# A change to a kernel

A Trainium2 kernel in raw Bass. Each change is traced through the code before it is run; then its result is given, and at the end why.

## The inputs

From the reference program:

~~~python
kernel_name = 'mk_decoder_preln_d2_seqx_r8_f08f6e'
~~~

The reference program's inputs, by name, type and shape:

~~~text
x: float32 [8, 128, 128]
ctx_768: float32 [8, 77, 96]
L0_attn_Wq: float32 [128, 1024]
L0_attn_Wkv: float32 [128, 2048]
L0_attn_Wo: float32 [1024, 128]
L0_attn_bo: float32 [128]
L0_attn_rel_emb: float32 [32, 16]
L0_xattn_Wq: float32 [128, 128]
L0_xattn_bq: float32 [128]
L0_xattn_Wk: float32 [96, 128]
L0_xattn_bk: float32 [128]
L0_xattn_Wv: float32 [96, 128]
L0_xattn_bv: float32 [128]
L0_xattn_Wo: float32 [128, 128]
L0_xattn_bo: float32 [128]
L0_ffn_gate_w: float32 [16, 128]
L0_ffn_expert_bias: float32 [16]
L0_ffn_w_gate: float32 [16, 128, 128]
L0_ffn_w_up: float32 [16, 128, 128]
L0_ffn_w_down: float32 [16, 128, 128]
L0_ffn_shared_gate_w: float32 [128, 128]
L0_ffn_shared_up_w: float32 [128, 128]
L0_ffn_shared_down_w: float32 [128, 128]
L1_attn_Wqkv: float32 [128, 384]
L1_attn_bqkv: float32 [384]
L1_attn_Wout: float32 [128, 128]
L1_attn_bout: float32 [128]
L1_attn_gamma: float32 [128]
L1_attn_beta: float32 [128]
L1_attn_W1: float32 [128, 512]
L1_attn_b1: float32 [512]
L1_attn_W2: float32 [512, 128]
L1_attn_b2: float32 [128]
L1_xattn_Wq: float32 [128, 128]
L1_xattn_bq: float32 [128]
L1_xattn_Wk: float32 [96, 128]
L1_xattn_bk: float32 [128]
L1_xattn_Wv: float32 [96, 128]
L1_xattn_bv: float32 [128]
L1_xattn_Wo: float32 [128, 128]
L1_xattn_bo: float32 [128]
L1_ffn_Wg: float32 [128, 8]
L1_ffn_W1: float32 [8, 128, 512]
L1_ffn_b1: float32 [8, 512]
L1_ffn_W2: float32 [8, 512, 128]
L1_ffn_b2: float32 [8, 128]
~~~

## The kernel

This version passes the check below. Parts that the changes do not touch are left out, as marked.

~~~python
from contextlib import ExitStack
import numpy as np
import concourse.bass as bass
from concourse import mybir
F32 = mybir.dt.float32
BF16 = mybir.dt.bfloat16
F32R = mybir.dt.float32r
ALU = mybir.AluOpType
ACT = mybir.ActivationFunctionType
AX = mybir.AxisListType.X
P = 128
B = 8
T = B * P
# ... lines 14 to 19 left out
CKV = 96
# ... lines 21 to 30 left out
NG = 4
# ... lines 32 to 36 left out
def free(ap, dims):
    return bass.AP(tensor=ap.tensor, offset=ap.offset, ap=[list(ap.ap[0])] + [list(d) for d in dims])
# ... lines 39 to 42 left out
    for _, rows, h0, nh in BLOCKS:
# ... lines 44 to 60 left out
        pick[[e, 32 + e, 64 + e], e, :] = 1.0
    earlier = (np.arange(P)[:, None] < np.arange(P)[None, :]).astype(np.float32)
    rank = np.broadcast_to(np.arange(E1, 0, -1, dtype=np.float32), (P, E1))
    in_group = (head[:, None] % HG == np.arange(HG)[None, :]).astype(np.float32)
    wide = np.concatenate([np.eye(P, dtype=np.float32), earlier, head_of, own, rank, in_group], 1)
    return np.ascontiguousarray(wide), hot, pick.reshape(CKV, E0 * P)
def program(nc, a, out, scratch, spread0, kstack):
    ctx = ExitStack()
    def tools(stack, tag):
        def sb(name, shape, dt=F32):
            return stack.enter_context(nc.sbuf_tensor(f"{tag}{name}", shape, dt))
        def ps(name, shape=(P, 512), dt=F32):
            return stack.enter_context(nc.psum_tensor(f"{tag}{name}", list(shape), dt))
        def sem(name):
            return stack.enter_context(nc.semaphore(f"{tag}{name}"))
        return sb, ps, sem
    def early_sems(tag, names):
        return {n: nc.alloc_semaphore(f"{tag}{n}") for n in names}
    sb, _, gsem = tools(ctx, "")
    x_all = sb("x_all", [P, B, P])
    xn_all = sb("xn_all", [P, B, P])
    xnT_all = sb("xnT_all", [P, T])
    consts = sb("consts", [P, 2 * P + 2 * H + E1 + HG])
    ident = consts[:, 0:P]
    earlier_f = consts[:, P:2 * P]
    head_of = consts[:, 2 * P:2 * P + H]
    own = consts[:, 2 * P + H:2 * P + 2 * H]
    rank = consts[:, 2 * P + 2 * H:2 * P + 2 * H + E1]
    head_in_group = consts[:, 2 * P + 2 * H + E1:]
    rows = sb("rows", [P, 8, P])
    bo_a0, bo_x0, bout_a1, b2_a1, gamma, beta, bo_x1 = (rows[:, k, :] for k in range(7))
    cols = sb("cols", [P, 16])
    ctx_kT = [sb(f"ctx_kT{l}", [P, B, NKV]) for l in range(2)]
    vx = [sb(f"vx{l}", [NKV, B, H, VW]) for l in range(2)]
# ... lines 95 to 114 left out
    stats_done, mv_done, rstd_done, normed, turn_done, copied = (
        gsem(s) for s in ("ln_stats", "ln_mv", "ln_rstd", "ln_normed", "ln_turned", "ln_copied"))
    norms = [0]
# ... lines 118 to 121 left out
    HB = B // 2
    def norm_vector(dve, n):
        for h in range(2):
            half = slice(HB * h, HB * h + HB)
            for b in range(HB * h, HB * h + HB):
                dve.bn_stats(stats[:, b, :], x_all[:, b, :]).then_inc(stats_done, 1)
            for b in range(HB * h, HB * h + HB):
                dve.wait_ge(stats_done, B * n + b + 1)
                dve.bn_aggr(mv[:, b, :], stats[:, b, :]).then_inc(mv_done, 1)
            dve.wait_ge(mv_done, (B + 2) * n + (HB + 1) * h + HB)
            dve.tensor_scalar(var[:, half], mv[:, half, 1], LN_EPS, None, ALU.add).then_inc(mv_done, 1)
        for b in range(B):
            dve.wait_ge(rstd_done, 2 * n + b // HB + 1)
            dve.tensor_scalar(xn_all[:, b, :], x_all[:, b, :], mv[:, b, 0:1], rstd[:, b:b + 1],
                              ALU.subtract, ALU.mult).then_inc(normed, 1)
    def norm_gpsimd(pool, n):
        for h in range(2):
# ... lines 139 to 156 stand in the diff
            if loads is not None:
                @block.sync
                def _(sp):
                    loads(sp)
            @block.vector
            def _(dve):
                norm_vector(dve, n)
            @block.gpsimd
            def _(pool):
                norm_gpsimd(pool, n)
            @block.tensor
            def _(pe):
                norm_tensor(pe, n, turned)
            @block.scalar
            def _(act):
                norm_scalar(act, n, turned)
    def setup_and_bias(bias0, w0):
        wq, wkv, wo = w0
        with ExitStack() as st:
            sb, ps, sem = tools(st, "su_")
            bv = [sb(f"bv{l}", [NKV, P]) for l in range(2)]
            hot = sb("hot", [32, 2 * P])
            rel = sb("rel", [32, H])
            relT = sb("relT", [H, 2 * P])
            reversed0 = sb("reversed0", [P, H, P])
            ctxT = sb("ctxT", [CKV, B * NKV])
            wk = sb("wk", [CKV, 2, P])
            wv = sb("wv", [CKV, 2 * P])
            p_rel = ps("p_rel", (H, 2 * P))
            p_k = [ps(f"p_k{j}") for j in range(4)]
            p_v = [ps(f"p_v{j}", (NKV, 2, 2 * P)) for j in range(2)]
            ld_rel, ld_ctx, ld_x, ld_bias, ld_bv = (sem(n) for n in ("ld_rel", "ld_ctx", "ld_x", "ld_bias", "ld_bv"))
            rel_mm, rel_out, rel_dram, bias_out = (sem(n) for n in ("rel_mm", "rel_out", "rel_dram", "bias_out"))
            k_mm, k_out, v_mm, v_out, ones_set, eps_set = (
                sem(n) for n in ("k_mm", "k_out", "v_mm", "v_out", "ones_set", "eps_set"))
            block = st.enter_context(nc.Block())
# ... lines 193 to 221 left out
            def _(act):
                act.dma_start(ctxT[:, :], a["ctxT"]).then_inc(ld_ctx, 16)
                for l, tag in ((0, "L0_xattn_"), (1, "L1_xattn_")):
                    act.dma_start(wk[:, l, :], a[tag + "Wk"]).then_inc(ld_ctx, 16)
                    act.dma_start(wv[:, P * l:P * l + P], a[tag + "Wv"]).then_inc(ld_ctx, 16)
                act.dma_start(consts[:, :], a["consts"]).then_inc(ld_ctx, 16)
                act.dma_start(cols[:, :], a["cols"]).then_inc(ld_ctx, 16)
                act.wait_ge(rel_mm, 1)
                act.activation(relT[:, :], p_rel[:, :], ACT.Copy).then_inc(rel_out, 1)
                act.wait_ge(ld_ctx, 16 * 7)
                for l in range(2):
                    for j in range(2):
                        act.wait_ge(k_mm, 2 * l + j + 1)
                        act.activation(ctx_kT[l][:, 4 * j:4 * j + 4, :], p_k[2 * l + j][:, 0:4 * NKV], ACT.Identity,
                                       bias=cols[:, 3 * l + 1:3 * l + 2]).then_inc(k_out, 1)
# ... lines 237 to 243 stand in the diff
                pe.matmul(p_rel[:, :], rel[:, :], hot[:, :], start=True, stop=True).then_inc(rel_mm, 1)
                pe.wait_ge(ld_ctx, 16 * 7)
                for l in range(2):
                    for j in range(2):
                        pe.matmul(p_k[2 * l + j][:, 0:4 * NKV], wk[:, l, :], ctxT[:, 4 * NKV * j:4 * NKV * (j + 1)],
                                  start=True, stop=True).then_inc(k_mm, 1)
                for b in range(B):
                    if b >= 4 and b % 2 == 0:
                        pe.wait_ge(v_out, b - 2)
# ... lines 253 to 259 stand in the diff
                    dve.memset(vx[l][:, :, :, DH], 1.0).then_inc(ones_set, 1)
                dve.wait_ge(ld_x, 16)
                norm_vector(dve, 0)
                dve.wait_ge(ld_bv, 32)
                for c in range(PAIRS):
                    dve.wait_ge(v_mm, 2 * c + 2)
                    for l in range(2):
                        src = p_v[c % 2][:, :, P * l:P * l + P].rearrange("p b (h d) -> p b h d", d=DH)
                        dve.tensor_tensor(vx[l][:, 2 * c:2 * c + 2, :, 0:DH], src,
                                          free(bv[l][:, :], [[0, 2], [DH, H], [1, DH]]), ALU.add).then_inc(v_out, 1)
            @block.gpsimd
            def _(pool):
                pool.memset(eps_pow[:, :], -0.5).then_inc(eps_set, 1)
                pool.wait_ge(eps_set, 1)
                norm_gpsimd(pool, 0)
    def attention0(bias0, w0):
        wq, wkv, wo = w0
        SC = float(DH0) ** -0.5
        G = 2 * H // NG
        with ExitStack() as st:
            sb, ps, sem = tools(st, "a0_")
            xs = sb("xs", [P, PT2])
            qz = sb("qz", [P, 2, NG, PT2])
            kT = sb("kT", [P, 2, 2, PT2])
            v = sb("v", [P, 2, 2, NG, DH0 + 1])
            s = [sb(f"s{j}", [P, NG, P]) for j in range(2)]
            p = [sb(f"p{j}", [P, NG, P]) for j in range(2)]
            pT = [sb(f"pT{j}", [P, NG, P]) for j in range(2)]
            m = sb("m", [P, 2, NG])
            r = sb("r", [P, 2, NG])
            o = sb("o", [P, 2, H * DH0])
            oT = sb("oT", [P, 2, 8, P])
            y = sb("y", [P, 2, P])
            pick_f = sb("pick_f", [CKV, E0 * P])
            raw = [sb(f"raw{j}", [P, 3 * P]) for j in range(2)]
            one = sb("one", [P, 1])
            k_hi, k_lo = (sb(n, [P, B * NKV], F32R) for n in ("k_hi", "k_lo"))
            blk = [sb(n, [P, B, HG * NKV], F32R) for n in ("blk_hi", "blk_lo")]
            fb = [ps(f"fill{j}") for j in range(2)]
            sbk = [ps(f"score{j}", (P, NG, P)) for j in range(2)]
            tb = [ps(f"turn{j}", (P, NG, P)) for j in range(2)]
            ob = [ps(f"pv{j}", (P, NG, P)) for j in range(2)]
            names = ("xs_ready", "zeros_set", "fill_done", "fill_out", "scores_done", "biased", "max_done", "shifted",
                     "exp_done", "turn_done", "turned_out", "pv_done", "recip_done", "normed", "oT_done", "oT_act",
                     "oT_dve", "y_done", "y_free", "k_split", "blk_hi_done", "blk_lo_done",
                     "blk_stored", "ld", "cast", "one_set", "landed0", "landed1")
            S = early_sems("a0_", names)
            block = st.enter_context(nc.Block())
            FILLS = 3 * H // NG
            def fills_out(k):
                return k + 1 + (k // 3 + 1)
            def all_pairs(engine, body):
                body(None, False)
                with engine.Fori(0, PAIRS - 1, 1) as i:
                    body(i, False)
                body(PAIRS - 1, True)
            @block.tensor
            def _(pe):
                pe.wait_ge(ld_w, 32)
                def body(i, last):
                    def fill(k):
                        hg, what = divmod(k, 3)
                        hg %= 4
                        if k >= 2:
                            pe.wait_ge(S["fill_out"], (16 * i if i is not None else 0) + fills_out(k - 2))
# ... lines 325 to 336 left out
                    if i is None:
# ... lines 338 to 342 left out
                    for n in range(G + 2):
# ... lines 344 to 355 left out
                        if 1 <= n <= G:
# ... lines 357 to 360 left out
                            for h in range(NG):
                                mm = pe.transpose(tb[g % 2][:, h, :], p[g % 2][:, h, :], ident)
# ... lines 363 to 367 left out
                        if n >= 2:
# ... lines 369 to 372 left out
                            if g >= 2:
                                pe.wait_ge(S["normed"], G * i + g - 1)
# ... lines 375 to 385 left out
                    pe.wait_ge(S["normed"], G * (i + 1))
# ... lines 387 to 404 left out
            def _(act):
                def body(i, last):
                    def fill_out(k):
                        hg, what = divmod(k, 3)
                        act.wait_ge(S["fill_done"], (FILLS * i if i is not None else 0) + k + 1)
                        bank = fb[k % 2][:, :].rearrange("p (j t) -> p j t", j=2)
                        if what == 0:
                            if hg >= 2:
                                act.wait_ge(S["scores_done"], G * i + 2 * hg - 2)
                            for half in range(2):
                                at = slice(64 * half, 64 * half + 64)
                                act.activation(qz[at, hg % 2, half:NG:2, :], bank[at, :, :],
                                               ACT.Copy).then_inc(S["fill_out"], 1)
                        elif what == 1:
                            act.activation(kT[:, hg % 2, :, :], bank, ACT.Copy).then_inc(S["fill_out"], 1)
                        else:
                            if hg >= 2:
                                act.wait_ge(S["pv_done"], G * i + 2 * hg - 2)
                            act.activation(v[:, hg % 2, :, :, 0:DH0], bank.rearrange("p j (h d) -> p j h d", d=DH0),
                                           ACT.Copy).then_inc(S["fill_out"], 1)
                    if i is None:
                        act.activation(xs[:, :], xnT_all[:, 0:PT2], ACT.Copy).then_inc(S["xs_ready"], 1)
# ... lines 427 to 430 left out
                    for n in range(G + 1):
# ... lines 432 to 434 left out
                        if n >= 1:
# ... lines 436 to 439 left out
                            act.activation(pT[g % 2][:, :, :], tb[g % 2][:, :, :], ACT.Copy).then_inc(S["turned_out"], 1)
# ... lines 441 to 447 left out
                        if n == 6 and not last:
                            act.activation(xs[:, :], xnT_all[:, bass.ds(PT2 * i + PT2, PT2)],
                                           ACT.Copy).then_inc(S["xs_ready"], 1)
# ... lines 451 to 455 left out
                    for b in range(2):
                        act.wait_ge(S["oT_done"], 4 * i + 2 * b + 1)
                        act.activation(oT[:, b, 0:4, :], fb[0][:, :], ACT.Copy).then_inc(S["oT_act"], 1)
                all_pairs(act, body)
            @block.vector
            def _(dve):
# ... lines 462 to 464 left out
                with dve.Fori(0, PAIRS, 1) as i:
                    for n in range(G + 2):
                        if n < G:
# ... lines 468 to 472 left out
                            dve.scalar_tensor_tensor(out=s[k][:, :, :], in0=sbk[k][:, :, :], scalar=SC,
                                                     in1=bias0[:, NG * hg:NG * hg + NG, :], op0=ALU.mult,
# ... lines 475 to 480 left out
                        if n >= 2:
# ... lines 482 to 487 left out
                            dve.tensor_tensor(dst, ob[g % 2][:, :, 0:DH0], free(r[:, g % 2, :], [[1, NG], [0, DH0]]),
                                              ALU.mult).then_inc(S["normed"], 1)
# ... lines 490 to 527 left out
            def _(pool):
# ... lines 529 to 542 left out
                        for b in range(B):
                            pool.tensor_tensor(blk[which][:, b, :].rearrange("p (h k) -> p h k", h=HG),
                                               free(src[:, NKV * b:NKV * b + NKV].bitcast(F32), [[0, HG], [1, NKV]]),
                                               free(head_in_group, [[1, HG], [0, NKV]]),
                                               ALU.mult).then_inc(S[done], 1)
                pool.memset(ones[:, :], 1.0).then_inc(S["cast"], 1)
                pool.tensor_copy(earlier[:, :], earlier_f).then_inc(S["cast"], 1)
                pool.tensor_copy(ident_bf[:, :], ident).then_inc(S["cast"], 1)
                pool.wait_ge(S["ld"], 80)
                pool.tensor_copy(pick[:, :, :].rearrange("p e m -> p (e m)"), pick_f[:, :]).then_inc(S["cast"], 1)
                for e in range(E0 + 1):
                    hi, lo = (k[:, e, :, :].rearrange("p k m -> p (k m)") for k in (we_hi, we_lo))
                    pool.wait_ge(S[f"landed{e % 2}"], 16 * (e // 2 + 1))
                    pool.tensor_tensor(hi, raw[e % 2][:, :], free(one[:, :], [[0, 3 * P]]), ALU.mult).then_inc(we_split, 1)
                    pool.wait_ge(we_split, 2 * e + 1)
                    pool.tensor_tensor(lo, raw[e % 2][:, :], hi.bitcast(F32), ALU.subtract).then_inc(we_split, 1)
        return S
    def cross_attention(l, loads=None):
        SC = float(DH) ** -0.5
        STEPS = 2 * B
        SLOTS = B + 2
        KEYS = 4
        bo = (bo_x0, bo_x1)[l]
        with ExitStack() as st:
            sb, ps, sem = tools(st, f"x{l}_")
            q_hi, q_lo = (sb(n, [P, T], F32R) for n in ("q_hi", "q_lo"))
            qs = sb("qs", [CKV, 4, T], F32R)
            ks = [sb(f"ks{j}", [CKV, 4, HG * NKV], F32R) for j in range(KEYS)]
            s = [sb(f"s{j}", [P, 2, HG, NKV]) for j in range(2)]
            p = [sb(f"p{j}", [P, 2, HG, NKV]) for j in range(2)]
            pT = [sb(f"pT{j}", [NKV, 2, HG * P]) for j in range(2)]
            m = [sb(f"m{j}", [P, 2, HG]) for j in range(2)]
            oS = [sb(f"oS{j}", [P, 4 * P]) for j in range(2)]
            r = sb("r", [P, H])
            o = [sb(f"o{j}", [P, P]) for j in range(2)]
            oT = [sb(f"oT{j}", [P, P]) for j in range(2)]
            sbk = [ps(f"score{j}", (P, 2, 512)) for j in range(2)]
            tb = ps("turn", (P, 2, 512))
# ... lines 581 to 586 stand in the diff
                     "y_done", "with_bias", "x_out", "stats_done", "aggr_done", "var_done", "rstd_done", "xn_done",
                     "xT_out", "pv_zeroed", "q_hi_out", "q_lo_out") + tuple(
                         f"qs_landed{j}" for j in range(4)) + tuple(f"ks_landed{j}" for j in range(KEYS))
            if not xsem:
                xsem.update({n: gsem("x_" + n) for n in names})
            S = xsem
            one_layer = {"q_done": 2, "q_hi_out": 2, "q_lo_out": 2, "with_bias": 1, "pv_zeroed": 1, "slot_done": SLOTS}
            one_layer |= {n: STEPS for n in ("scores_done", "scores_read", "max_done", "shifted", "exp_done",
                                             "turn_done", "turned_out", "pv_done")}
            one_layer |= {f"qs_landed{j}": 16 * 6 for j in range(4)}
            one_layer |= {f"ks_landed{j}": 16 * (B // KEYS) for j in range(KEYS)}
            since = {n: l * one_layer.get(n, B) for n in names}
            bank_read = "scores_read" if l == 0 else "shifted"
            block = st.enter_context(nc.Block())
# ... lines 601 to 606 left out
            def _(sp):
# ... lines 608 to 614 left out
                        for part, (src, out) in enumerate(((q_hi, "q_hi_out"), (q_hi, "q_hi_out"), (q_lo, "q_lo_out"))):
                            sp.wait_ge(S[out], since[out] + j + 1)
                            for g in (2 * pair, 2 * pair + 1):
                                sp.dma_start(qs[32 * part:32 * part + 32, g, half].bitcast(F32),
                                             src[32 * g:32 * g + 32, half].bitcast(F32)).then_inc(landed, 16)
                    if j == 0:
                        for b in range(1, KEYS):
                            keys(b)
                if loads is not None:
                    loads(sp)
                for b in range(KEYS, B):
                    sp.wait_ge(S["scores_done"], since["scores_done"] + 2 * (b - KEYS) + 2)
                    keys(b)
# ... lines 628 to 633 stand in the diff
                pe.wait_ge(S["q_lo_out"], since["q_lo_out"] + 2)
                pe.wait_ge(S["pv_zeroed"], since["pv_zeroed"] + 1)
                for n in range(2 * SLOTS + 5):
                    b = batch_at(n, 7)
                    if b is not None:
                        pe.wait_ge(S["oT_out"], since["oT_out"] + b + 1)
                        if n >= STEPS:
                            pe.wait_ge(S["shifted"], since["shifted"] + STEPS)
                        else:
                            pe.wait_ge(S[bank_read], since[bank_read] + n - 1)
                        if b >= 1:
                            pe.wait_ge(S["x_out"], since["x_out"] + b)
                        pe.matmul(sbk[n % 2][:, 0, SPARE:SPARE + P], oT[b % 2][:, :], wox[l][:, :], start=True,
# ... lines 647 to 662 left out
                    if not odd and 0 <= k < SLOTS:
                        if k < B:
                            pe.wait_ge(S["normed"], since["normed"] + k + 1)
# ... lines 666 to 686 left out
                    if 0 <= k < STEPS:
# ... lines 688 to 690 left out
                        for u in range(2):
                            for j in range(HG):
                                mm = pe.transpose(tb[0:NKV, u, P * j:P * j + P], p[k % 2][:, u, j, :], ident)
                        mm.then_inc(S["turn_done"], 1)
                    b = batch_at(n, 4)
                    if b is not None:
                        pe.wait_ge(S["o_out"], since["o_out"] + b + 1)
                        if b >= 1:
                            pe.wait_ge(S["oT_out"], since["oT_out"] + b)
                        if b >= 3:
                            pe.wait_ge(S["xT_out"], since["xT_out"] + b - 2)
                        for hg in range(4):
                            mm = pe.transpose(bk[:, P * hg:P * hg + P], oS[b % 2][:, P * hg:P * hg + P], ident)
                        mm.then_inc(S["back_done"], 1)
            @block.scalar
# ... lines 706 to 711 stand in the diff
                for n in range(2 * SLOTS + 5):
                    k, odd = divmod(n - 6, 2)
                    if not odd and 0 <= k < SLOTS:
                        act.wait_ge(S["slot_done"], since["slot_done"] + k + 1)
                        if k < B:
                            if k >= 2:
                                act.wait_ge(S["y_done"], since["y_done"] + k - 1)
                            act.activation(oT[k % 2][:, :], bk[:, 0:P], ACT.Copy).then_inc(S["oT_out"], 1)
                        if k >= 2:
                            act.activation(xnT_all[:, P * (k - 2):P * (k - 1)], bk[:, P:2 * P],
                                           ACT.Copy).then_inc(S["xT_out"], 1)
                    b = batch_at(n, 3)
                    if b is not None:
                        act.wait_ge(S["pv_done"], since["pv_done"] + 2 * b + 2)
                        if b >= 2:
                            act.wait_ge(S["back_done"], since["back_done"] + b - 1)
                        act.activation(oS[b % 2][:, :], ob[:, :], ACT.Copy).then_inc(S["o_out"], 1)
                    k = n - 1
                    if 0 <= k < STEPS:
                        act.wait_ge(S["turn_done"], since["turn_done"] + k + 1)
                        if k >= 2:
                            act.wait_ge(S["pv_done"], since["pv_done"] + k - 1)
                        act.activation(pT[k % 2][:, :, :], tb[0:NKV, :, :], ACT.Copy).then_inc(S["turned_out"], 1)
                    if n < STEPS:
                        act.wait_ge(S["shifted"], since["shifted"] + n + 1)
                        if n >= 2:
                            act.wait_ge(S["turn_done"], since["turn_done"] + n - 1)
                        act.activation(p[n % 2][:, :, :, :], s[n % 2][:, :, :, :], ACT.Exp,
# ... lines 740 to 745 stand in the diff
                    dve.wait_ge(S["q_hi_out"], since["q_hi_out"] + j + 1)
                    dve.scalar_tensor_tensor(out=q_lo[:, half], in0=sbk[j][:, 0, :], scalar=cols[:, 3 * l:3 * l + 1],
                                             in1=q_hi[:, half].bitcast(F32), op0=ALU.add,
                                             op1=ALU.subtract).then_inc(S["q_lo_out"], 1)
                for n in range(2 * B + 8):
                    maxima = free(m[n % 2][:, 0, 0:1], [[HG, 2], [1, HG], [0, NKV]])
                    if n < STEPS:
                        dve.wait_ge(S["scores_done"], since["scores_done"] + n + 1)
                        if n >= 2:
                            dve.wait_ge(S["exp_done"], since["exp_done"] + n - 1)
                        if l == 0:
                            dve.tensor_scalar(s[n % 2][:, :, :, :], scores(n), CLAMP / SC, -CLAMP / SC, ALU.min,
# ... lines 758 to 761 left out
                    if b is not None:
# ... lines 763 to 767 left out
                    if b is not None:
# ... lines 769 to 779 left out
                    if b is not None:
                        dve.wait_ge(S["stats_done"], since["stats_done"] + b + 1)
                        dve.bn_aggr(mv[:, b, :], stats[:, b, :]).then_inc(S["aggr_done"], 1)
                        dve.wait_ge(S["aggr_done"], since["aggr_done"] + b + 1)
                        dve.tensor_scalar(var[:, b:b + 1], mv[:, b, 1:2], LN_EPS, None,
                                          ALU.add).then_inc(S["var_done"], 1)
                    b = batch_at(n, 5)
                    if b is not None:
                        dve.wait_ge(S["back_done"], since["back_done"] + b + 1)
                        dve.reciprocal(r[:, :], back[:, :, DH]).then_inc(S["recip_done"], 1)
                        dve.wait_ge(S["recip_done"], since["recip_done"] + b + 1)
                        if b >= 2:
                            dve.wait_ge(S["slot_done"], since["slot_done"] + b - 1)
                        dve.tensor_tensor(o[b % 2][:, :].rearrange("p (h d) -> p h d", d=DH), back[:, :, 0:DH],
# ... lines 794 to 799 stand in the diff
                    maxima = free(m[n % 2][:, 0, 0:1], [[HG, 2], [1, HG], [0, NKV]])
                    if l == 0 and n < STEPS:
                        pool.wait_ge(S["max_done"], since["max_done"] + n + 1)
                        pool.tensor_tensor(s[n % 2][:, :, :, :], s[n % 2][:, :, :, :], maxima,
                                           ALU.subtract).then_inc(S["shifted"], 1)
                    b = batch_at(n, 8)
                    if b is not None:
                        pool.wait_ge(S["var_done"], since["var_done"] + b + 1)
                        pool.tensor_tensor(rstd[:, b:b + 1], var[:, b:b + 1], eps_pow[:, b:b + 1],
                                           ALU.pow).then_inc(S["rstd_done"], 1)
                        pool.wait_ge(S["rstd_done"], since["rstd_done"] + b + 1)
                        pool.tensor_scalar(xn_all[:, b, :], x_all[:, b, :], mv[:, b, 0:1], rstd[:, b:b + 1],
                                           ALU.subtract, ALU.mult).then_inc(S["xn_done"], 1)
    def store():
        with ExitStack() as st:
            _, _, sem = tools(st, "st_")
            stored = sem("stored")
            block = st.enter_context(nc.Block())
            @block.sync
            def _(sp):
                sp.dma_start(out.rearrange("b t d -> t b d"), x_all[:, :, :]).then_inc(stored, 16)
                sp.wait_ge(stored, 16)
    with ctx:
        with ExitStack() as early:
            sb0, _, _ = tools(early, "w0_")
            bias0 = sb0("bias", [P, H, P])
# ... lines 826 to 836 stand in the diff
    left, n = comb, before
    for k in range(3):
        part = parts[:, :, 32 * k:32 * k + experts]
        dve.tensor_copy(part, left).then_inc(split, 1)
        n += 1
        dve.wait_ge(split, n)
        if k < 2:
            dve.tensor_tensor(rest[:, :, 0:experts], left, part, ALU.subtract).then_inc(split, 1)
            n += 1
            dve.wait_ge(split, n)
            left = rest[:, :, 0:experts]
def mixture0(nc, tools, spread, x_all, xnT_all, consts, tables, w_hi, w_lo, w_split):
    ident = consts[:, 0:P]
    _, _, _, _, gate_w, ebias, _, _, _, routing = tables
    HALF = T // 2
    HB = B // 2
# ... lines 853 to 859 left out
    with ExitStack() as st:
        sb, ps, sem = tools(st, "e0_")
# ... lines 862 to 871 left out
        gb = [ps(f"gate{j}") for j in range(2)]
        ub = [ps(f"up{j}") for j in range(3)]
        yb = [ps(f"y{j}") for j in range(2)]
        rb = ps("route")
# ... lines 876 to 878 left out
        S = {n: sem(n) for n in names} | routing
        block = st.enter_context(nc.Block())
# ... lines 881 to 899 left out
        def _(pe):
# ... lines 901 to 935 left out
            for b in range(B):
                mm = pe.matmul(logits[:, b, :], xnT_all[:, P * b:P * b + P], gate_w[:, :], start=True, stop=True)
# ... lines 938 to 952 left out
        def _(act):
            def high_part(u):
# ... lines 955 to 957 left out
                act.activation(h_hi[u % 2][:, :], h[u % 2][:, :], ACT.Copy).then_inc(S["hi_done"], 1)
            def combine_out(half):
                part = slice(HALF * half, HALF * half + HALF)
                act.wait_ge(S["wT_turned"], half + 1)
                act.activation(wT[:, part], rb[0:E0, :], ACT.Copy).then_inc(S["wT_ready"], 1)
            def y_out(half):
                act.wait_ge(S["y_done"], LAST_OF[half] + 1)
                act.activation(yT[half][:, :], yb[half][:, :], ACT.Copy).then_inc(S["yT_out"], 1)
            act.wait_ge(S["logits_done"], 1)
            act.activation(scores[:, :, :], logits, ACT.Sigmoid).then_inc(S["scored"], 1)
            for half in range(2):
                part = slice(HALF * half, HALF * half + HALF)
                act.activation(x_hi[:, part], xnT_all[:, part], ACT.Copy).then_inc(S["x_hi_done"], 1)
# ... lines 971 to 996 left out
        def _(dve):
            for half in range(2):
                part = slice(HALF * half, HALF * half + HALF)
                dve.wait_ge(S["x_hi_done"], half + 1)
                dve.tensor_tensor(x_lo[:, part], xnT_all[:, part], x_hi[:, part].bitcast(F32),
# ... lines 1002 to 1008 left out
            def route(half):
                mine = range(HB * half, HB * half + HB)
                at = slice(HB * half, HB * half + HB)
                own_values(dve.tensor_tensor(sel[:, at, :], scores[:, at, :], free(ebias[:, :], [[0, HB], [1, E0]]), ALU.add))
                own_values(*[dve.max(best[:, b, :], sel[:, b, :]) for b in mine])
                own_values(*[dve.match_replace(left[:, b, :], best[:, b, :], sel[:, b, :], LOWEST) for b in mine])
# ... lines 1015 to 1021 left out
            def values(u):
                dve.wait_ge(S["up_done"], u + 1)
                if u >= 2:
                    dve.wait_ge(S["lo_done"], u - 1)
                if u < ROUTED:
                    dve.wait_ge(S["gated"], u + 1)
                    by = g[u % 2]
                else:
                    dve.wait_ge(S["weighted"], routed(u) + 1)
                    by = gc[routed(u) % 2]
                dve.tensor_tensor(h[u % 2][:, :], ub[u % 3][:, :], by[:, :], ALU.mult).then_inc(S["made"], 1)
# ... lines 1033 to 1044 left out
            for u in range(N):
                values(u)
# ... lines 1047 to 1052 left out
def attention1(nc, a, tools, layer_norm, x_all, xn_all, xnT_all, consts, rows, cols, eps_pow):
# ... lines 1054 to 1070 left out
    HB = B // 2
# ... lines 1072 to 1076 left out
    with ExitStack() as top:
        sb, _, top_sem = tools(top, "a1_")
# ... lines 1079 to 1110 left out
        layer_norm("n3_", loads)
        with ExitStack() as st:
            _, ps, sem = tools(st, "b1_")
            sbk = [ps(f"score{j}") for j in range(4)]
            tb = [ps(f"turn{j}", (P, 4, P)) for j in range(2)]
            pv = [ps(f"pv{j}") for j in range(2)]
            ob = [k[:, 0:H * (DH + 1)].rearrange("p (h d) -> p h d", h=H) for k in pv]
            names = ("vm_set", "xk_ready", "qk_done", "qk_out", "q_ready", "v_done", "v_out", "kb_done", "scores_done",
                     "max_done", "shifted", "exp_done", "turn_done", "turned_out", "pv_done", "recip_done", "normed",
                     "oT_done", "oT_out", "y_done", "step", "var_ready", "rstd_ready", "h_ready", "hT_done", "hT_out",
                     "up_done", "relu_done", "down_done")
            S = {n: sem(n) for n in names}
            block = st.enter_context(nc.Block())
# ... lines 1124 to 1131 left out
            def _(pe):
                pe.wait_ge(ld, 64)
                for h in range(2):
                    for j in (1, 0):
                        pe.matmul(sbk[2 * h + j][:, :], wqkv[:, P * j:P * j + P], xnT_all[:, HT * h:HT * h + HT],
                                  start=True, stop=True).then_inc(S["qk_done"], 1)
                for h in range(2):
                    pe.wait_ge(S["xk_ready"], 4 * h + 4)
                    for b in range(HB * h, HB * h + HB):
                        for row, h0, nh, reps, _, keys, at in VALUES:
                            lhs = xnT_all[:, P * b:P * b + P] if at is None else xk[:, b, at:at + reps * keys]
                            mm = pe.matmul(tb[h][row:row + reps * keys, b % HB, DH * h0:DH * (h0 + nh)], lhs,
                                           wqkv[:, 2 * P + DH * h0:2 * P + DH * (h0 + nh)], start=True, stop=True)
                    mm.then_inc(S["v_done"], 1)
                def body(i, first, steps):
                    last = isinstance(i, int) and i == PAIRS
                    for n in steps:
# ... lines 1149 to 1161 left out
                        if here(first, last, k):
# ... lines 1163 to 1168 left out
                            for j, (col, n_rows, _, _) in enumerate(GBLOCKS[g]):
                                at = col - SPLIT * g
                                mm = pe.transpose(tb[g][0:n_rows, j, :], p[k % 4][:, at:at + n_rows], ident)
                            mm.then_inc(S["turn_done"], 1)
                        k = n - PV
                        if here(first, last, k):
                            b, g = divmod(k, 2)
                            pe.wait_ge(S["turned_out"], NTO * i + turns(k))
                            if g == 0 and not (first and b < 2):
                                pe.wait_ge(S["normed"], 2 * i + b - 1)
# ... lines 1179 to 1183 left out
                for b in range(B):
                    pe.wait_ge(S["normed"], b + 1)
# ... lines 1186 to 1190 left out
                for h in range(2):
                    pe.wait_ge(S["h_ready"], h + 1)
                    for b in range(HB * h, HB * h + HB):
                        mm = pe.transpose(tb[h][:, b % HB, :], hh[:, b, :], ident)
# ... lines 1195 to 1209 left out
            def _(act):
                act.preload_act_table(ACT.Exp)
                for h in range(2):
                    for _, _, _, reps, stride, keys, at in VALUES[1:]:
                        act.activation(free(xk[:, HB * h, at:at + 1], [[XK, HB], [keys, reps], [1, keys]]),
                                       free(xnT_all[:, HT * h:HT * h + 1], [[P, HB], [0, reps], [stride, keys]]),
                                       ACT.Copy).then_inc(S["xk_ready"], 1)
# ... lines 1217 to 1222 left out
                act.activation(qs[0][:, :], q[:, 0:P], ACT.Copy).then_inc(S["q_ready"], 1)
                def body(i, first, steps):
                    last = isinstance(i, int) and i == PAIRS
                    for n in steps:
                        if not last:
                            b, g = divmod(n, 2)
                            if g == 0:
                                act.wait_ge(S["scores_done"], NGP * i + n + 1)
                                act.activation(qs[1 - b][:, :], q[:, bass.ds(PT2 * i + P * (b + 1), P)],
                                               ACT.Copy).then_inc(S["q_ready"], 1)
# ... lines 1233 to 1238 left out
                        if here(first, last, k):
# ... lines 1240 to 1243 left out
                            if g == 0:
                                act.activation(pT[0][:, :, :], tb[0][:, :, :], ACT.Copy).then_inc(S["turned_out"], 1)
                            else:
                                for j, (_, n_rows, _, _) in enumerate(GBLOCKS[1]):
                                    act.activation(pT[1][0:n_rows, j, :], tb[1][0:n_rows, j, :],
                                                   ACT.Copy).then_inc(S["turned_out"], 1)
# ... lines 1250 to 1254 left out
                for h in range(2):
                    act.wait_ge(S["hT_done"], h + 1)
                    act.wait_ge(S["y_done"], B)
                    act.activation(hT[:, HT * h:HT * h + HT], tb[h][:, :, :], ACT.Copy).then_inc(S["hT_out"], 1)
# ... lines 1259 to 1277 left out
            def _(dve):
# ... lines 1279 to 1282 left out
                for h in range(2):
                    dve.wait_ge(S["v_done"], h + 1)
                    for r0, r1, h0, h1 in ((0, P, 0, 10), (0, 64, 10, 14), (64, 80, 14, 16)):
                        src = tb[h][r0:r1, :, DH * h0:DH * h1].rearrange("p b (h d) -> p b h d", d=DH)
# ... lines 1287 to 1289 left out
                def body(i, first, steps):
                    last = isinstance(i, int) and i == PAIRS
                    for n in steps:
# ... lines 1293 to 1311 left out
                        if g == 1 and here(first, last, b):
# ... lines 1313 to 1315 left out
                            dve.tensor_tensor(o[:, bass.ds(2 * i + b, 1), :].rearrange("p b (h d) -> p (b h) d", d=DH),
                                              ob[b % 2][:, :, 0:DH],
                                              free(r[:, b % 2, :], [[1, H], [0, DH]]), ALU.mult).then_inc(S["normed"], 1)
# ... lines 1319 to 1327 left out
                def norm(k, h):
# ... lines 1329 to 1343 left out
                for h in range(2):
                    norm(h, h)
# ... lines 1346 to 1349 left out
                for h in range(2):
                    dve.wait_ge(S["down_done"], h + 1)
                    own_values(dve.tensor_tensor(ys[h], pv[h][:, :].rearrange("p (b d) -> p b d", d=P), ns[h], ALU.add))
                    norm(2 + h, h)
                    own_values(dve.tensor_tensor(xs[h], xs[h], ys[h], ALU.add))
def mixture1(nc, a, tools, cross_attention, x_all, xn_all, xnT_all, consts, tables):
    ident = consts[:, 0:P]
    rank = consts[:, 2 * P + 2 * H:2 * P + 2 * H + E1]
    pick, ident_bf, earlier, ones, _, _, wg, b2, x_done, routing = tables
    NF = FF // P
    with ExitStack() as top:
        sb, _, top_sem = tools(top, "m1_")
# ... lines 1362 to 1390 left out
        with ExitStack() as st:
            sb, ps, sem = tools(st, "e1_")
# ... lines 1393 to 1400 left out
            hb = [ps(f"h{j}") for j in range(4)]
            cb = [ps(f"weight{j}") for j in range(2)]
            yb = [ps(f"y{j}") for j in range(2)]
            lb, pos1, pos2 = (k[:, 0:B * E1].rearrange("p (b e) -> p b e", b=B) for k in (cb[0], cb[1], yb[1]))
            turned = cb[0][0:CKV, :].bitcast(BF16)
            names = ("exp_ready", "exp_done", "step", "cast_done", "pos_done", "w1_split", "w2_split", "hi_done", "lo_done", "b2_done", "b2_out", "zeroed", "h_done", "gelu_done", "c_done", "c_out", "y_done", "scaled", "added",
                     "turn_done")
            S = {n: sem(n) for n in names} | routing
            block = st.enter_context(nc.Block())
# ... lines 1410 to 1420 left out
            def _(pe):
# ... lines 1422 to 1452 left out
                for b in range(B):
                    mm = pe.matmul(lb[:, b, :], xnT_all[:, P * b:P * b + P], wg[:, :], start=True, stop=True)
# ... lines 1455 to 1465 left out
                for pos, mine in ((pos1, mbf1), (pos2, mbf2)):
                    pe.matmul(pos, earlier[:, :], mine[:, :, :], start=True, stop=False)
                    if pos is pos2:
# ... lines 1469 to 1471 left out
                    for b in range(B - 1):
                        mm = pe.matmul(pos[:, b + 1:B, :], ones[:, :], free(mine[:, b, :], [[0, B - 1 - b], [1, E1]]),
# ... lines 1474 to 1476 left out
                for b in range(B):
                    mm = pe.transpose(turned[:, P * b:P * b + P], parts[:, b, :], ident_bf[:, :])
# ... lines 1479 to 1498 left out
            def _(act):
                def gelus(u, k, j, lot, first=False):
# ... lines 1501 to 1507 left out
                    for f in range(NF + 1):
# ... lines 1509 to 1512 left out
                        if f >= 1:
                            act.wait_ge(S["gelu_done"], NF * u + f)
                            act.activation(h_hi[half][f - 1][:, :], h[half][f - 1],
                                           ACT.Copy).then_inc(S["hi_done"], 1)
                def weight(u, k, first=False):
# ... lines 1518 to 1521 left out
                    act.activation(cs[half][:, :], cb[half][:, :], ACT.Copy).then_inc(S["c_out"], 1)
                for k in range(2):
                    part = slice(HALF * k, HALF * k + HALF)
                    act.activation(x_hi[:, part], xnT_all[:, part], ACT.Copy).then_inc(S["x_hi_done"], 1)
# ... lines 1526 to 1531 left out
                act.activation(wT[:, :], turned, ACT.Copy).then_inc(S["wT_ready"], 1)
# ... lines 1533 to 1564 left out
            def _(dve):
                for k in range(2):
                    part = slice(HALF * k, HALF * k + HALF)
                    dve.wait_ge(S["x_hi_done"], k + 3)
                    dve.tensor_tensor(x_lo[:, part], xnT_all[:, part], x_hi[:, part].bitcast(F32),
# ... lines 1570 to 1581 left out
                def first_of_best(mask, values, value_max):
                    done(dve.tensor_tensor(t1[:, :, :], values, each(value_max), ALU.is_equal))
# ... lines 1584 to 1678 left out
~~~

## The check

Each version is built for the chip and then run in the instruction-level simulator with its race detector on. The run must end, and the outputs must be finite and agree with the reference within bounds. A version can fail by a data race, a semaphore race, a deadlock, NaN or inf, wrong values, a read of memory that it has not written, or a refusal by the build. The simulator fills memory that was never written with NaN and refuses most reads of bytes that still belong to an earlier tile.

## Change 1, to the kernel above

~~~diff
--- before.py
+++ after.py
@@ -139,18 +139,18 @@
             half = slice(HB * h, HB * h + HB)
             pool.wait_ge(mv_done, (B + 2) * n + (HB + 1) * (h + 1))
             pool.tensor_tensor(rstd[:, half], var[:, half], eps_pow[:, half], ALU.pow).then_inc(rstd_done, 1)
-    def norm_tensor(pe, n, turned):
-        for b in range(B):
+    def norm_tensor(pe, n, turned, half=None):
+        for b in range(B) if half is None else range(HB * half, HB * half + HB):
             pe.wait_ge(normed, B * n + b + 1)
             pe.transpose(turned[b // 4][:, P * (b % 4):P * (b % 4) + P], xn_all[:, b, :], ident).then_inc(turn_done, 1)
-    def norm_scalar(act, n, turned):
-        for j in range(2):
+    def norm_scalar(act, n, turned, half=None):
+        for j in range(2) if half is None else (half,):
             act.wait_ge(turn_done, B * n + 4 * j + 4)
-            act.activation(xnT_all[:, 512 * j:512 * j + 512], turned[j][:, :], ACT.Copy).then_inc(copied, 1)
+            act.activation(xnT_all[:, 512 * j:512 * j + 512], turned[j], ACT.Copy).then_inc(copied, 1)
     def layer_norm(tag, loads=None):
         with ExitStack() as st:
             _, ps, _ = tools(st, tag)
-            turned = [ps(f"turned{j}") for j in range(2)]
+            turned = [ps(f"turned{j}")[:, :] for j in range(2)]
             norms[0] += 1
             n = norms[0]
             block = st.enter_context(nc.Block())
@@ -237,7 +237,7 @@
                 act.wait_ge(ld_bias, 16)
                 act.activation(bias0[:, :, :], free(reversed0[:, 0, P - 1:P], [[P, H], [-1, P]]),
                                ACT.Copy).then_inc(bias_out, 1)
-                norm_scalar(act, 0, p_k[2:4])
+                norm_scalar(act, 0, [k[:, :] for k in p_k[2:4]])
             @block.tensor
             def _(pe):
                 pe.wait_ge(ld_rel, 32)
@@ -253,7 +253,7 @@
                     pe.matmul(p_v[(b // 2) % 2][:, b % 2, :], ctxT[:, NKV * b:NKV * b + NKV], wv[:, :],
                               start=True, stop=True).then_inc(v_mm, 1)
                 pe.wait_ge(k_out, 4)
-                norm_tensor(pe, 0, p_k[2:4])
+                norm_tensor(pe, 0, [k[:, :] for k in p_k[2:4]])
             @block.vector
             def _(dve):
                 for l in range(2):
@@ -581,6 +581,9 @@
             ob = ps("pv", (P, 4 * P))
             bk = ps("back", (P, 4 * P))
             back = bk[:, :].rearrange("p (h c) -> p h c", c=32)
+            norms[0] += 1
+            norm = norms[0]
+            turned = [tb[:, j, :] for j in range(2)]
             SPARE = HG * NKV
             names = ("q_done", "q_out", "scores_done", "scores_read", "max_done", "shifted", "exp_done", "turn_done",
                      "turned_out", "pv_done", "o_out", "back_done", "recip_done", "normed", "slot_done", "oT_out",
@@ -628,6 +631,8 @@
             @block.tensor
             def _(pe):
                 for j in range(2):
+                    norm_tensor(pe, norm, turned, half=j)
+                    pe.wait_ge(copied, 2 * norm + j + 1)
                     pe.matmul(sbk[j][:, 0, :], wqx[l][:, :], xnT_all[:, 512 * j:512 * j + 512], start=True,
                               stop=True).then_inc(S["q_done"], 1)
                 pe.wait_ge(S["q_hi_out"], since["q_hi_out"] + 2)
@@ -706,6 +711,7 @@
             def _(act):
                 act.preload_act_table(ACT.Exp)
                 for j in range(2):
+                    norm_scalar(act, norm, turned, half=j)
                     act.wait_ge(S["q_done"], since["q_done"] + j + 1)
                     act.activation(q_hi[:, 512 * j:512 * j + 512], sbk[j][:, 0, :], ACT.Identity,
                                    bias=cols[:, 3 * l:3 * l + 1]).then_inc(S["q_hi_out"], 1)
@@ -740,6 +746,7 @@
                                        scale=SC).then_inc(S["exp_done"], 1)
             @block.vector
             def _(dve):
+                norm_vector(dve, norm)
                 dve.memset(ob[:, :], 0.0).then_inc(S["pv_zeroed"], 1)
                 for j in range(2):
                     half = slice(512 * j, 512 * j + 512)
@@ -794,6 +801,8 @@
                                           free(r[:, 0:1], [[1, H], [0, DH]]), ALU.mult).then_inc(S["normed"], 1)
             @block.gpsimd
             def _(pool):
+                norm_gpsimd(pool, norm)
+                pool.wait_ge(normed, B * (norm + 1))
                 pool.tensor_tensor(x_all[:, :, :], x_all[:, :, :], free(bo, [[0, B], [1, P]]),
                                    ALU.add).then_inc(S["with_bias"], 1)
                 for n in range(2 * B + 8):
@@ -826,11 +835,9 @@
             w0 = (sb0("wq", [P, H * DH0]), sb0("wkv", [P, 2 * H * DH0]), sb0("wo", [P, 8, P]))
             setup_and_bias(bias0, w0)
             nc.clear_and_free_semaphores(list(attention0(bias0, w0).values()))
-        layer_norm("n1_")
         cross_attention(0)
         mixture0(nc, tools, spread0, x_all, xnT_all, consts, tables, we_hi, we_lo, we_split)
         attention1(nc, a, tools, layer_norm, x_all, xn_all, xnT_all, consts, rows, cols, eps_pow)
-        layer_norm("n4_")
         mixture1(nc, a, tools, cross_attention, x_all, xn_all, xnT_all, consts, tables)
         store()
 def split_weights(dve, comb, experts, parts, rest, split, before=0):
~~~

### Trace

1. The diff, hunk by hunk.
- `norm_tensor` and `norm_scalar` gain `half`. `turned` becomes a list of access patterns, used without slicing in the activation.
- `layer_norm` and the setup calls pass `[:, :]` views. The buffers are the same.
- `cross_attention` takes a norm number and sets `turned = [tb[:, j, :] ...]` over the two PSUM banks of `tb`.
- PE: per half, four transposes, a wait on `copied`, then the q matmul.
- ACT: `norm_scalar` per half, before the `q_done` wait.
- DVE: `norm_vector` before the `ob` memset.
- Pool: `norm_gpsimd` and a wait on `normed` before `x_all` takes the bias.
- `layer_norm("n1_")` and `layer_norm("n4_")` go, and with them two blocks.

2. Are the norm numbers still dense? Setup is 0. `cross_attention(0)` makes `norms[0]` 1. `attention1` calls `layer_norm("n3_", loads)`, giving 2. `mixture1` receives `cross_attention`, and the second call gives 3. Each round adds 8 to `stats_done`, 10 to `mv_done`, 2 to `rstd_done`, 8 to `normed`, 8 to `turn_done` and 2 to `copied`, so bases of 8n, 10n and 2n agree.

3. Trace for norm 1. DVE half 0: `stats_done` goes from 8 to 12, with waits 9 to 12. `mv_done` goes from 10 to 14; the wait is 10 + 0 + 4 = 14, then var makes 15. Half 1 runs to 19 (wait 10 + 5 + 4 = 19), then 20. Pool waits 15, then 20, and raises `rstd_done` to 3, then 4. DVE waits 3 for b = 0..3 and 4 for b = 4..7; `normed` runs 9 to 16. Pool waits `normed` at 8*2 = 16. All values are reachable.

4. PE and ACT for norm 1. PE half 0 waits `normed` 9 to 12, transposes into `tb` bank 0, and raises `turn_done` to 12. ACT waits 8 + 0 + 4 = 12, copies to `xnT_all[:, 0:512]`, and `copied` becomes 3. PE waits 2*1 + 0 + 1 = 3 and issues the q matmul into `sbk[0]`; ACT waits `q_done` 1. Half 1: `normed` 13 to 16, `turn_done` 16, `copied` 4, `q_done` 2. Is there a cycle? DVE reaches its `q_hi_out` wait only after all of `norm_vector`, which depends on Pool alone, and Pool's first work needs only DVE. No cycle. Norm 3 with `since` for layer 1 shifts every base alike.

5. PSUM banks. The printed tensors are `sbk` at two times two banks, `tb` two, `ob` one and `bk` one: eight, as before. Can PE write a `tb` bank while ACT reads it? Half 1 writes bank 1 after `copied` for half 0. The probability transposes into `tb[0:NKV, u, ...]` follow PE's wait for `copied` 2*norm + 2, so ACT's last read has completed. The transposes have fp32 input, 128 columns each, inside one bank. The operands are legal: PE reads SBUF, ACT reads PSUM, and Pool touches SBUF only.

6. `x_all`: Pool rewrites it in place with `bo`. DVE's statistics reads and the eight normalising reads must be finished. The statistics reads finish before DVE's own `stats_done` waits; the normalising reads are what `pool.wait_ge(normed, B * (norm + 1))` waits for. That line closes the new hazard.

7. `stats`, `mv`, `var`, `rstd` are reused by the block's later norm. DVE passes `q_hi_out` at j = 1, which implies PE's q matmul 1, hence `normed` at 8(n+1), so its own reads of `mv` and `rstd` are over before it writes `mv[:, b, :]` again. Pool's reads of `var` ended before `rstd_done`, which DVE waited for. Pool's new write to `rstd` follows its own wait on `normed`.

8. `xn_all`: Pool's later write at stage 8 against PE's transposes. It follows `var_done`, which needs `stats_done`. The line incrementing that in the block is left out, but its place in the pipeline is after attention output that PE made, in order, after `copied` 2n+2. `xnT_all`: ACT's rewrite by `xT_out` comes after its `q_done` wait at j = 1, so both q matmuls have read it.

9. What the removed blocks ordered. After `attention0`, `nc.clear_and_free_semaphores(...)` frees 28 semaphores, and `xsem` allocates 36 next. Previously the n1 block, with its end, lay between. Could an engine meet a stale value on a reused number? PE, ACT and DVE enter behind `normed`, `turn_done` and `rstd_done`, all held by Pool's `norm_gpsimd`. SP is not held this way: its first printed waits are on `q_hi_out`. If the clear ran on one engine with no barrier, SP's wait could race it. Which engine clears, and whether a barrier goes with it, is not printed, and the Trainium skill does not say.

10. Correction to the weight of step 9: printed code already has close neighbours. `setup_and_bias` exits its semaphore stack and `attention0` allocates afresh with no block between; `mixture0` does the same before `attention1`, whose `loads` follow at once. These use scoped semaphores, not the bulk clear, so they are suggestive, not decisive. The verdict cannot rest on an unseen barrier being missing.

11. n4's removal: `mixture1` begins with its own tiles and then calls `cross_attention(1, loads)`; lines 1362 to 1390 are left out. The SP loads now overlap the norm; the norm's buffers `x_all`, `xn_all` and `xnT_all` are global and held apart from stacked tiles.

12. `preload_act_table(ACT.Exp)` is followed by Copy activations. The Trainium skill's page on activation LUTs puts copy in every table set, so no wrong table is in play.

13. Weighing: all counts, banks and reuse orders close. The riskiest new access is Pool's in-place bias on `x_all`, closed by the `normed` wait. The residual risk is a semaphore race at the bulk clear, which no printed line shows. The forecast is a pass.

Verdict before the run: it passes the check (chance of passing: 71 in 100).

### Result

The version failed with a semaphore race.

~~~text
SemaphoreRace: SP (I-1328) waits for semaphore $157 x_q_hi_out >= 1 but is not ordered after Pool (I-1322) (cleared it to 0), which can make it false again: on hardware the wait may pass before that, after it, or never.
~~~

## Trying a fix

Step 9 found it: Pool's instruction 1322 is the bulk clear after `attention0`, semaphore $157 is reused as `x_q_hi_out`, and SP's instruction 1328 waits for 1. A block end between them, without a norm, also covers any earlier SP use in the left-out lines.

~~~diff
--- before.py
+++ after.py
@@ -836,4 +836,8 @@
             setup_and_bias(bias0, w0)
             nc.clear_and_free_semaphores(list(attention0(bias0, w0).values()))
+        with nc.Block() as cleared:
+            @cleared.gpsimd
+            def _(pool):
+                pool.wait_ge(rstd_done, 2)
         cross_attention(0)
         mixture0(nc, tools, spread0, x_all, xnT_all, consts, tables, we_hi, we_lo, we_split)
~~~

Pool enters the small block after its clear, and its end should hold SP as the removed n1 block's end did. `rstd_done` is already 2 after norm 0, so the wait ends. No count or buffer changes. No bulk clear stands before `cross_attention(1, loads)`, so n4 needs no such block. A second fault, hidden so far, remains the main risk. Chance of passing: 83 in 100.

The patched version passed the check.

The run confirms that joining the engines between Pool's clear and the reuse cures the race, though the version was not run on a chip. The order is more than needed: `pool.wait_ge(rstd_done, 2)` repeats Pool's own count, and the block's end holds every engine, giving back one of the two joins that the change removed. A `normed` wait ahead of SP's first use could hold SP alone, untested.

## Why change 1 failed

The deciding rule is the message's: a wait must be ordered after a clear that can make it false again. The order of the increment does not help. ACT's increment already follows Pool's clear through `rstd_done`, `normed` and `turn_done`, yet a count left by `attention0` could satisfy SP's wait early. Before the change, the end of the `layer_norm("n1_")` block likely held SP back; that code is not printed.

A chip could be harmed (not run): the Trainium skill calls the engines unsynchronized, so SP could copy `q_hi` before ACT writes it.

The trace in hindsight. Step 10 went wrong. Step 9 had named the place exactly. Step 10 then discounted it by pointing to scoped semaphores in `setup_and_bias`, `mixture0` and `attention1`, while admitting that they do not use the bulk clear. That comparison says nothing about a clear after `attention0`'s block.

The printed facts were enough for suspicion to win. The diff deletes `layer_norm("n1_")`, the only block between `nc.clear_and_free_semaphores(...)` and `cross_attention(0)`, and SP has no part in the added norm. Step 13's claim that all reuse orders close was therefore false, and its ranking put the `x_all` bias above the real fault. Step 11 also erred, without bearing on the result: `loads(sp)` stands after SP's waits on `q_hi_out` and `q_lo_out`, which for `j` = 1 come after the whole norm, so these loads do not overlap it. The patched version passed with both norms still inside `cross_attention`.

The counts of 28 and 36, the bases 8n, 10n and 2n, and the `normed` wait of 16 recount correctly.

To carry over. When a change removes a block that stands between a bulk semaphore clear and new semaphores that may reuse the numbers, check for each engine that its first wait on them is ordered after the clear; an increment ordered after it does not protect the wait from a stale count.
